# Placement of the last group's layer-2 output tile in the tail schedule of a four-layer GNN kernel

A Trainium2 kernel in Tile, reviewed for correctness before it was run.

## The reference

~~~python
import numpy as np
import jax
import jax.numpy as jnp
def _softmax(x, axis=-1):
    return jax.nn.softmax(x, axis=axis)
def _gelu(x):
    return jax.nn.gelu(x, approximate=True)
def _silu(x):
    return jax.nn.silu(x)
def _sigmoid(x):
    return jax.nn.sigmoid(x)
def _layernorm(x, axis=-1, eps=1e-5):
    m = jnp.mean(x, axis=axis, keepdims=True)
    v = jnp.var(x, axis=axis, keepdims=True)
    return (x - m) / jnp.sqrt(v + eps)
def _scatter_add(tgt, idx, src, axis=0):
    return tgt.at[idx].add(src)
def _segment_sum(src, seg, n):
    return jax.ops.segment_sum(src, seg, n)
kernel_name = 'mk_adj_resnorm_d4_adj_512_889e3e'
def setup_inputs(seed: int = 0):
    np.random.seed(seed)
    _w = jnp.asarray
    def _rec_inputs():
        import jax
        import jax.numpy as jnp
        _gk = jax.random.key(seed)
        x = -0.0003929 + 0.9999 * jax.random.normal(jax.random.fold_in(_gk, 1), (128, 128, 512), jnp.float32)
        _w = (1.0 + jnp.arange(128, dtype=jnp.float32)) ** -0.5
        _w = _w / _w.mean()
        _pij = jnp.clip(0.03125 * _w[:, None] * _w[None, :], 0.0, 1.0)
        _a = jax.random.uniform(jax.random.fold_in(_gk, 2), (128, 128)) < _pij
        _a = jnp.logical_or(_a, jnp.eye(128, dtype=bool))
        _af = _a.astype(jnp.float32)
        _af = _af * jax.random.uniform(jax.random.fold_in(_gk, 3), (128, 128), jnp.float32, 0.05, 1)
        adj = _af
        return x, adj
    x, adj = _rec_inputs()
    def _L0_gnn_setup():
        import jax, jax.numpy as jnp
        import numpy as np
        B, N, D, O = (8, 4096, 512, 512)
        key = jax.random.key(seed)
        k1, k2, k3, k4 = jax.random.split(key, 4)
        x = jax.random.normal(k1, (B, N, D), dtype=jnp.float32)
        adj = jax.random.uniform(k2, (N, N), dtype=jnp.float32)
        weight = jax.random.normal(k3, (D, O), dtype=jnp.float32) * 0.02
        bias = jax.random.normal(k4, (O,), dtype=jnp.float32) * 0.02
        return {'x': x, 'adj': adj, 'weight': weight, 'bias': bias}
    _L0_gnn_all = _L0_gnn_setup()
    _L0_gnn_in = {k: v for k, v in _L0_gnn_all.items() if k in ('weight', 'bias', )}
    del _L0_gnn_all
    def _L1_gnn_setup():
        import jax, jax.numpy as jnp
        import numpy as np
        B, N, D = (8, 2048, 512)
        key = jax.random.key(seed)
        k1, k2, k3, k4, k5 = jax.random.split(key, 5)
        neuron_states = jax.random.normal(k1, (B, N, D), dtype=jnp.float32)
        adjacency = jax.random.randint(k2, (N, N), 0, 2).astype(jnp.float32)
        scale = 1.0 / np.sqrt(D)
        Wq = jax.random.normal(k3, (D, D), dtype=jnp.float32) * scale
        Wk = jax.random.normal(k4, (D, D), dtype=jnp.float32) * scale
        Wv = jax.random.normal(k5, (D, D), dtype=jnp.float32) * scale
        return {'neuron_states': neuron_states, 'adjacency': adjacency, 'Wq': Wq, 'Wk': Wk, 'Wv': Wv}
    _L1_gnn_all = _L1_gnn_setup()
    _L1_gnn_in = {k: v for k, v in _L1_gnn_all.items() if k in ('Wq', 'Wk', 'Wv', )}
    del _L1_gnn_all
    def _L2_gnn_setup():
        import jax, jax.numpy as jnp
        import numpy as np
        ALPHA = 0.2
        key = jax.random.key(seed)
        k0, k1, k2, k3 = jax.random.split(key, 4)
        B, N, C, F = (64, 1024, 512, 512)
        x = jax.random.normal(k0, (B, N, C), dtype=jnp.float32)
        W = jax.random.normal(k1, (C, F), dtype=jnp.float32) * (1.414 / np.sqrt(C + F))
        a = jax.random.normal(k2, (2 * F, 1), dtype=jnp.float32) * (1.414 / np.sqrt(2 * F + 1))
        beta = jnp.ones((1,), dtype=jnp.float32)
        mask = (jax.random.uniform(k3, (N, N)) < 0.3).astype(jnp.float32)
        return {'x': x, 'W': W, 'a': a, 'beta': beta, 'mask': mask}
    _L2_gnn_all = _L2_gnn_setup()
    _L2_gnn_in = {k: v for k, v in _L2_gnn_all.items() if k in ('W', 'a', 'beta', )}
    del _L2_gnn_all
    def _L3_gnn_setup():
        import jax, jax.numpy as jnp
        import numpy as np
        key = jax.random.key(seed)
        k1, k2, k3, k4 = jax.random.split(key, 4)
        B, D, N = (4, 128, 512)
        scale = 1.0 / np.sqrt(2 * D)
        x = jax.random.normal(k1, (B, D, N), dtype=jnp.float32)
        W1 = jax.random.normal(k2, (D, D), dtype=jnp.float32) * scale
        W2 = jax.random.normal(k3, (D, D), dtype=jnp.float32) * scale
        b = jax.random.normal(k4, (D,), dtype=jnp.float32) * scale
        return {'x': x, 'W1': W1, 'W2': W2, 'b': b}
    _L3_gnn_all = _L3_gnn_setup()
    _L3_gnn_in = {k: v for k, v in _L3_gnn_all.items() if k in ('b', )}
    del _L3_gnn_all
    return {
        "x": x,
        "adj": adj,
        "L0_gnn_weight": _L0_gnn_in["weight"],
        "L0_gnn_bias": _L0_gnn_in["bias"],
        "L1_gnn_Wq": _L1_gnn_in["Wq"],
        "L1_gnn_Wk": _L1_gnn_in["Wk"],
        "L1_gnn_Wv": _L1_gnn_in["Wv"],
        "L2_gnn_W": _L2_gnn_in["W"],
        "L2_gnn_a": _L2_gnn_in["a"],
        "L2_gnn_beta": _L2_gnn_in["beta"],
        "L3_gnn_b": _L3_gnn_in["b"],
    }
def reference(x, adj, L0_gnn_weight, L0_gnn_bias, L1_gnn_Wq, L1_gnn_Wk, L1_gnn_Wv, L2_gnn_W, L2_gnn_a, L2_gnn_beta, L3_gnn_b):
    import jax
    import jax.numpy as jnp
    def _L0_gnn_ref(x, adj, weight, bias):
        import jax, jax.numpy as jnp
        import numpy as np
        B, N, D, O = (8, 4096, 512, 512)
        y = jnp.einsum('nm,bmd->bnd', adj, x)
        out = jnp.einsum('bnd,do->bno', y, weight) + bias
        return out
    def _L1_gnn_ref(neuron_states, adjacency, Wq, Wk, Wv):
        import jax, jax.numpy as jnp
        import numpy as np
        B, N, D = (8, 2048, 512)
        q = jnp.einsum('bnd,ed->bne', neuron_states, Wq)
        k = jnp.einsum('bnd,ed->bne', neuron_states, Wk)
        v = jnp.einsum('bnd,ed->bne', neuron_states, Wv)
        rel = jnp.einsum('bnd,bmd->bnm', q, k)
        rel = adjacency.T[None, :, :] * rel
        rel = rel / jnp.linalg.norm(rel, axis=2, keepdims=True)
        return jnp.einsum('bnm,bmd->bnd', rel, v)
    def _L2_gnn_ref(x, W, a, beta, mask):
        import jax, jax.numpy as jnp
        import numpy as np
        ALPHA = 0.2
        F_ = W.shape[1]
        h = jnp.einsum('bnc,cf->bnf', x, W)
        a1, a2 = (a[:F_, 0], a[F_:, 0])
        s1 = jnp.einsum('bnf,f->bn', h, a1)
        s2 = jnp.einsum('bnf,f->bn', h, a2)
        e = jax.nn.leaky_relu(s1[:, :, None] + s2[:, None, :], negative_slope=ALPHA)
        e = e * mask[None, :, :]
        att = jax.nn.softmax(e, axis=2)
        h_prime = jnp.einsum('bij,bjf->bif', att, h)
        return jax.nn.elu(h_prime + beta * h)
    def _L3_gnn_ref(x, W1, W2, b):
        import jax, jax.numpy as jnp
        import numpy as np
        A = jnp.einsum('od,bdn->bon', W1, x)
        C = jnp.einsum('od,bdn->bon', W2, x) + b[None, :, None]
        pre = A[:, :, None, :] + (C - A)[:, :, :, None]
        out = jnp.max(jax.nn.relu(pre), axis=-1)
        return out
    x = _layernorm(x + _L0_gnn_ref(x, adj, L0_gnn_weight, L0_gnn_bias), axis=-1)
    x = _layernorm(x + _L1_gnn_ref(x, adj, L1_gnn_Wq, L1_gnn_Wk, L1_gnn_Wv), axis=-1)
    x = _layernorm(x + _L2_gnn_ref(x, L2_gnn_W, L2_gnn_a, L2_gnn_beta, adj), axis=-1)
    x = _layernorm(x + _L3_gnn_ref(x, adj, adj, L3_gnn_b), axis=-1)
    return x
~~~

## The kernel before

This version deadlocked:

~~~text
DeadlockException: Deadlock detected!
Tile x3_31_16005 (needed by I-16006, InstTensorScalarPtr from kernel.py::18) is waiting for a slot of tag 'x3' of pool 'data' (bufs=2); all of that tag's slots are held by x3_29_15605, x3_30_15974.
Tile p_z_31_3_16033 (needed by I-16034, InstMatmult from kernel.py::18) is waiting for a slot of tag 'ps' of pool 'psum' (bufs=3); all of that tag's slots are held by p_a_29_1_15988, p_a_29_2_15990, p_a_29_3_16031.
If the tiles on a line above must be live at the same time, raise bufs= for their tag or give some of them another tag.
  line 820, in kernel: with _tile.TileContext(nc) as tc:
~~~

~~~python
from contextlib import ExitStack
import concourse.bass as bass
import concourse.tile as tile
from concourse import mybir
from concourse.masks import make_identity
from concourse._compat import with_exitstack
FP = mybir.dt.float32
AF = mybir.ActivationFunctionType
ALU = mybir.AluOpType
AX = mybir.AxisListType
EPS = 1e-5
ALPHA = 0.2
class InOrder:
    def __init__(self, tc, engine):
        self.tc, self.engine = tc, engine
    def __getattr__(self, name):
        op = getattr(self.engine, name)
        return lambda *args, **kw: self.tc.keep_in_program_order(op(*args, **kw))
@with_exitstack
def kernel_body(
    ctx: ExitStack,
    tc: tile.TileContext,
    x: bass.AP,
    adj: bass.AP,
    w0: bass.AP,
    bias0: bass.AP,
    wq: bass.AP,
    wk: bass.AP,
    wv: bass.AP,
    w2: bass.AP,
    a2: bass.AP,
    beta: bass.AP,
    b3: bass.AP,
    out: bass.AP,
):
    nc = tc.nc
    pe, dve, act, pool = (InOrder(tc, e) for e in (nc.tensor, nc.vector, nc.scalar, nc.gpsimd))
    sync = InOrder(tc, nc.sync)
    B, N, D = x.shape
    P = 128
    assert N == P and D % P == 0
    K = D // P
    Q = P // 32
    H = D // 2
    G = 4
    NG = B // G
    WARM = 8
    assert B % G == 0 and K == 4
    const = ctx.enter_context(tc.tile_pool(name="const", bufs=1))
    data = ctx.enter_context(tc.tile_pool(name="data", bufs=2))
    work = ctx.enter_context(tc.tile_pool(name="work", bufs=1))
    small = ctx.enter_context(tc.tile_pool(name="small", bufs=4))
    psum = ctx.enter_context(tc.tile_pool(name="psum", bufs=1, space=bass.MemoryType.PSUM))
    dram = ctx.enter_context(tc.tile_pool(name="dram", bufs=2, space=bass.MemoryType.DRAM))
    def bank(name):
        return psum.tile([P, D], FP, tag="ps", name=name, bufs=3)
    def on_all(row, n):
        return bass.AP(tensor=row.tensor, offset=row.offset, ap=[[0, P], [1, n]])
    adj_sb = const.tile([P, P], FP)
    nc.sync.dma_start(adj_sb, adj)
    x1, x2, x3 = {}, {}, {}
    def load(g):
        x1[g] = data.tile([P, G, D], FP, tag="x1", name=f"x1_{g}", bufs=3)
        if g == 0:
            for b in range(G):
                nc.sync.dma_start(x1[g][:, b, :], x[b])
                if b == 1:
                    nc.sync.dma_start(bias_sb, on_all(bias0, D))
        else:
            sync.dma_start(x1[g], x[g * G : (g + 1) * G].rearrange("b n d -> n b d"))
    bias_sb = const.tile([P, D], FP)
    load(0)
    w0_sb = const.tile([P, K, D], FP)
    nc.scalar.dma_start(w0_sb, w0.rearrange("(k p) f -> p k f", p=P))
    wq_sb = work.tile([P, K, D], FP, tag="tv", name="wq_sb")
    nc.sync.dma_start(wq_sb, wq.rearrange("(k p) f -> p k f", p=P))
    wk_sb = work.tile([P, K, D], FP, tag="c", name="wk_sb")
    nc.sync.dma_start(wk_sb, wk.rearrange("(k p) f -> p k f", p=P))
    wv_sb = work.tile([P, K, D], FP, tag="xB", name="wv_sb")
    nc.sync.dma_start(wv_sb, wv.rearrange("(k p) f -> p k f", p=P))
    w2_sb = const.tile([P, K, D], FP)
    nc.sync.dma_start(w2_sb, w2.rearrange("(k p) f -> p k f", p=P))
    a_sb = data.tile([P, 2, D], FP, tag="x3", name="a_sb")
    nc.sync.dma_start(a_sb.rearrange("p s d -> p (s d)"), on_all(a2, 2 * D))
    beta_sb = const.tile([P, 1], FP)
    nc.sync.dma_start(beta_sb, on_all(beta, 1))
    b3_sb = const.tile([P, 1], FP)
    nc.sync.dma_start(b3_sb, b3.rearrange("(p o) -> p o", o=1))
    bias_halves = {0: bias_sb[:, :H], 2: bias_sb[:, H:]}
    ident = const.tile([P, P], FP)
    make_identity(nc, ident)
    for tag, n in (("r0", 2), ("r12", 1)):
        for i in range(n):
            r = psum.tile([P, 2, H], FP, tag=tag, name=f"first_{tag}_{i}", bufs=n)
            pe.matmul(r, ident, ident[:, None, :].to_broadcast([P, G, P]), start=True, stop=True)
    mhalf = const.tile([P, G], FP)
    dve.memset(mhalf, -0.5)
    adjT = const.tile([P, P], FP)
    pt = bank("p_adjT")
    pe.transpose(pt[:, :P], adj_sb, ident)
    dve.tensor_copy(adjT, pt[:, :P])
    warm = bank("p_warm")
    for i in range(WARM):
        pe.matmul(warm[:, :P], ident, ident, start=True, stop=True)
    adj_b = adj_sb[:, None, :].to_broadcast([P, G, P])
    adjT_b = adjT[:, None, :].to_broadcast([P, G, P])
    m_qk = const.tile([P, K, D], FP)
    wvT = const.tile([P, K, D], FP)
    wa = psum.tile([P, 2, D], FP, tag="wa", name="wa")
    wa_sum = const.tile([P, 2], FP)
    beta_i = const.tile([P, P], FP)
    beta_b = beta_i[:, None, :].to_broadcast([P, G, P])
    def weight_blocks(at, key, w, keep=0, tag=None):
        def blk(kh, ch):
            return w[:, 2 * kh : 2 * kh + 2, H * ch : H * ch + H]
        t = {}
        def factor(i):
            if i == 0:
                home, args = (const, {}) if tag is None else (data, dict(tag=tag))
                u = home.tile([P, 3 + keep, 2, H], FP, name=f"t_{key}", **args)
                t.update({2: u[:, 0], 3: u[:, 1], 4: u[:, 2]})
                t[1] = u[:, 3] if keep else blk(0, 1)
                bw[key] = {
                    1: blk(0, 0), 2: blk(1, 0), 3: blk(1, 1), 4: t[4], 5: t[1], 6: t[2], 7: t[3],
                }
            to, left, op, right = (
                (3, blk(1, 1), ALU.subtract, blk(0, 1)),
                (2, t[3], ALU.add, blk(0, 0)),
                (4, blk(1, 0), ALU.subtract, t[2]),
                (1, blk(0, 1), ALU.subtract, blk(0, 0)),
            )[i]
            dve.tensor_tensor(t[to], left, right, op)
        for i in range(4):
            emit(at[i], factor, i)
    bw = {}
    def prepare_v(c):
        pv = bank(f"p_wv{c}")
        for e in range(K):
            pe.transpose(pv[:, e * P : (e + 1) * P], wv_sb[:, e, c * P : (c + 1) * P], ident)
        act.copy(wvT[:, c, :], pv)
    col = const.tile([P, 2, K], FP)
    def prepare_dots(k):
        for i in range(2):
            scr = work.tile([P, D], FP, tag="scr", name=f"scr_wa_{i}_{k}", bufs=2)
            dve.scalar_tensor_tensor(
                scr,
                w2_sb[:, k, :],
                1.0,
                a_sb[:, i, :],
                op0=ALU.mult,
                op1=ALU.mult,
                accum_out=col[:, i, k : k + 1],
            )
    def prepare_rows():
        for i in range(2):
            for k in range(K):
                pe.transpose(
                    wa[:, i, k * P : (k + 1) * P],
                    col[:, i, k : k + 1].to_broadcast([P, P]),
                    ident,
                )
    pieces = []
    def emit(at, f, *args):
        pieces.append((at, lambda: f(*args)))
    def each(at, f):
        for b in range(len(at)):
            emit(at[b], f, b)
    def row(at, step, n=G):
        return [at + i * step for i in range(n)]
    TABLE = dict(
        load=[-20], y=row(0.5, 1), y_sums=row(4.3, 0.5), y_w=row(7, 1, 7),
        stats0=row(14.4, 0.4), norm0=[16.2], apply0=row(16.8, 0.33),
        turn=row(21.4, 1), turn_blocks=row(18.4, 0.6),
        move=row(20.5, 0.1), x_sums=row(25.3, 0.5), m=row(28, 1, 7), scores=row(36.5, 1),
        masked=[39.95], squares=[40.4], turn_rel=[40.3],
        move_rel=row(41.2, 0.1), inverse=[42.5], v=row(42, 1, 7), attend=row(50.6, 1),
        residual=row(51.0, 1), dots=[51.7, 53.8, 54.9, 55.6], norm1=[54.6], scale=[57.2],
        apply1=row(65.4, 0.33),
        spread=[57.3], leaky=[62.6], weighted=[62.9], greatest=[63.9], exps=[64.0],
        divide=[65.2], turn_att=[68.6], with_beta=[69.0], turn_blocks_2=[65.7], move_2=[65.8], gather=row(71.5, 1),
        z_sums=row(75.3, 0.5), z_w=row(77, 1, 7), exp=[86.0, 87.0, 96.0, 99.6],
        elu=[86.4, 87.4, 96.8, 100.3], norm2=[101.4], apply2=row(102.4, 0.33),
        widen=[104.2, 104.9, 105.6, 106.3], top=[104.7, 105.4, 106.1, 106.8],
        norm3=[107.4], apply3=row(108.4, 0.33), store=[109.8],
    )
    FIRST = {
        0: dict(stats0=row(15.8, 0.02), norm0=[15.95], apply0=row(18.0, 0.1), turn=row(20.4, 0.3),
                dots=row(57.8, 0.1), scale=[58.9], spread=[61.6]),
        1: dict(y=row(-9.5, 0.3), y_sums=row(-4.0, 0.1), apply0=row(18.0, 0.1), turn=row(20.3, 0.3),
                x_sums=row(22.5, 0.5)),
    }
    LAST = {
        NG - 3: dict(
            exp=[0.8, 10.5, 13.0, 18.0], elu=[4.4, 12.3, 17.2, 20.9], norm2=[23.3],
            apply2=row(24.6, 0.8), squares3=row(28.0, 0.8), widen=[44.7, 54.9, 55.0, 59.3],
            top=[45.6, 58.77, 58.78, 61.05], norm3=[64.32], apply3=row(66.0, 0.8), store=[69.0],
        ),
        NG - 2: dict(
            scale=[4.2], apply1=row(4.5, 0.9), spread=[6.9], leaky=[7.4], weighted=[9.0],
            greatest=[11.5], exps=[12.2], divide=[14.6], turn_att=[18.35], with_beta=[19.6],
            gather=row(33.1, 0.9), z_sums=row(37.0, 0.05),
            z_w=[37.2, 38.9, 41.0, 42.7, 44.9, 46.6, 48.3], exp=[50.3, 51.0, 53.0, 57.0],
            elu=[51.95, 54.2, 58.8, 64.35], norm2=[66.6], apply2=row(67.9, 0.8),
            widen=[69.3, 70.2, 74.5, 77.3], top=[74.3, 74.9, 76.2, 77.7], stats3=row(75.7, 0.05),
            norm3=[75.95], apply3=row(79.0, 0.8), store=[82.0],
        ),
        NG - 1: dict(
            m=[0.0, 1.73, 3.46, 5.2, 7.4, 9.1, 10.8], scores=row(12.7, 0.9), masked=[16.4],
            squares=[17.2], turn_rel=[20.3], inverse=[19.0],
            v=[16.7, 18.4, 20.6, 22.3, 24.0, 25.8, 27.5],
            attend=row(29.4, 0.86), residual=row(30.4, 0.87), stats1=row(33.9, 0.1),
            norm1=[34.3], dots=row(34.4, 0.1), scale=[42.7], apply1=row(39.0, 0.8),
            spread=[44.0], leaky=[44.1], weighted=[45.6],
            greatest=[47.0], exps=row(48.0, 0.6), divide=row(48.7, 0.6),
            turn_att=row(49.2, 0.6), with_beta=row(49.7, 0.6), gather=[50.0, 50.9, 55.2, 59.6],
            z_w=[51.8, 56.1, 60.4, 63.9], exp=[55.3, 59.6, 63.9, 67.5],
            elu=[56.5, 62.0, 67.5, 70.9], norm2=[58.75, 64.3, 69.8, 73.2],
            apply2=[60.2, 65.8, 71.3, 74.7], widen=[67.45, 68.4, 73.4, 76.0],
            stats3=[61.1, 66.65, 74.1, 76.5], norm3=[62.0, 67.45, 74.2, 76.6],
            top=[69.86, 73.25, 75.5, 77.0],
            apply3=[70.9, 74.3, 76.4, 78.0], store=[71.8, 75.2, 77.3, 78.9],
        ),
    }
    SLOT = 2.48
    LAST_M = 28.0 * (NG - 1) + 28
    def times(g):
        t = {key: [28.0 * g + v for v in at] for key, at in TABLE.items()}
        t.update({key: [28.0 * g + v for v in at] for key, at in FIRST.get(g, {}).items()})
        t.update({key: [LAST_M + v / SLOT for v in at] for key, at in LAST.get(g, {}).items()})
        return t
    ORDER = (1, 2, 6, 5, 7, 3, 4)
    REGION = {1: 0, 6: 0, 7: 0, 4: 0, 2: 1, 5: 2, 3: 2}
    BLOCK = {1: (0, 0), 2: (0, 0), 6: (0, 1), 3: (0, 1), 5: (1, 1), 7: (1, 1), 4: (1, 0)}
    def left_factors(at, s, aT, tag, name, keep):
        def blk(nh, kh):
            return s[aT][:, 2 * kh : 2 * kh + 2, 2 * P * nh : 2 * P * (nh + 1)]
        def first():
            sums = work.tile([P, 3 + keep, 2, 2 * P], FP, tag=tag, name=f"s_{name}")
            s1, s2, s4 = (sums[:, i] for i in range(3))
            s3 = sums[:, 3] if keep else blk(1, 0)
            s["f"] = {1: blk(0, 0), 2: blk(0, 1), 3: s4, 4: blk(1, 1), 5: s1, 6: s2, 7: s3}
            pool.tensor_tensor(s1, blk(1, 0), blk(1, 1), ALU.add)
        emit(at[0], first)
        emit(at[1], lambda: pool.tensor_tensor(s["f"][6], s["f"][5], blk(0, 0), ALU.subtract))
        emit(at[2], lambda: pool.tensor_tensor(s["f"][7], blk(0, 0), blk(1, 0), ALU.subtract))
        emit(at[3], lambda: pool.tensor_tensor(s["f"][3], blk(0, 1), s["f"][6], ALU.subtract))
    def by_rows(p, a, b, first):
        for j in range(2):
            for k in range(2):
                pe.matmul(
                    p[:, j, :],
                    a[:, k, j * P : (j + 1) * P],
                    b[:, k, :],
                    start=(first and j == 0 and k == 0),
                    stop=(j == 1 and k == 1),
                    skip_group_check=True,
                )
    def by_columns(p, a, b, first):
        for c in range(2):
            for k in range(2):
                pe.matmul(
                    p[:, c, :],
                    b[:, k, c * P : (c + 1) * P],
                    a[:, k, :],
                    start=(first and c == 0 and k == 0),
                    stop=(c == 1 and k == 1),
                    skip_group_check=True,
                )
    def product(at, name, mul, s, w, c, fresh, begin=None, before=None, lead=0.7):
        r = {}
        def fill(where):
            r[where] = region(where)
            act.copy(r[where], before[where][:, None, :].to_broadcast([P, 2, H]))
        def region(where):
            return psum.tile(
                [P, 2, H],
                FP,
                tag="r0" if where == 0 else "r12",
                name=f"r{where}_{name}",
                bufs=2 if where == 0 else 1,
            )
        def step(i):
            if i == 1 and begin is not None:
                begin()
            where = REGION[i]
            first = i in (1, 2, 5)
            if first and before is not None and where in before:
                first = False
            elif first:
                r[where] = region(where)
            mul(r[where], s["f"][i], bw[w][i], first)
        def out(i):
            p, dst = r[REGION[i]], c(*BLOCK[i])
            if fresh and i in (1, 6, 5, 4):
                act.copy(dst, p)
            else:
                dve.tensor_tensor(dst, p, dst, ALU.add)
        for n, i in enumerate(ORDER):
            if before is not None and i in (1, 5):
                emit(at[n] - (0.7 if i == 5 else lead), fill, REGION[i])
            emit(at[n], step, i)
            emit(at[n] + 0.72, out, i)
    def rows_of(t):
        return lambda nh, ch: t()[:, 2 * nh : 2 * nh + 2, H * ch : H * ch + H]
    def stats(s, g, b, t):
        if b == 0:
            s["mv"] = small.tile([P, G, 2], FP, tag="mv", name=f"mv_{g}", bufs=6)
        st = small.tile([P, 6], FP, tag="st", name=f"st_{g}_{b}")
        dve.bn_stats(st, t)
        dve.bn_aggr(s["mv"][:, b, :], st)
    def norm(at, apply_at, s, g, t):
        n = G // len(at)
        def spread(i):
            sl = slice(i * n, i * n + n)
            ve = small.tile([P, n], FP, tag=f"ve{n}", name=f"ve_{g}_{i}")
            dve.tensor_scalar(ve, s["mv"][:, sl, 1], EPS, None, op0=ALU.add)
            s["r", i] = small.tile([P, n], FP, tag=f"rstd{n}", name=f"rstd_{g}_{i}")
            pool.tensor_tensor(s["r", i], ve, mhalf[:, sl], ALU.pow)
        def shift(i):
            sl = slice(i * n, i * n + n)
            s["nm", i] = small.tile([P, n], FP, tag=f"nmean{n}", name=f"nmean_{g}_{i}")
            dve.scalar_tensor_tensor(
                s["nm", i], s["mv"][:, sl, 0], -1.0, s["r", i], op0=ALU.mult, op1=ALU.mult
            )
        def apply(b):
            i, j = b // n, b % n
            act.activation(
                t()[:, b, :],
                t()[:, b, :],
                AF.Identity,
                bias=s["nm", i][:, j : j + 1],
                scale=s["r", i][:, j : j + 1],
            )
        each(at, spread)
        for i in range(len(at)):
            emit(apply_at[i * n] - 0.1, shift, i)
        each(apply_at, apply)
    def layer0(g, t):
        s = {}
        def aggregate(b):
            if b == 0:
                s["yT"] = work.tile([P, K, G * P], FP, tag="aT_yz", name=f"yT_{g}")
            p = bank(f"p_y_{g}_{b}")
            for k in range(K):
                pe.matmul(
                    p[:, k * P : (k + 1) * P],
                    x1[g][:, b, k * P : (k + 1) * P],
                    adjT,
                    start=True,
                    stop=True,
                )
            act.copy(
                s["yT"][:, :, b * P : (b + 1) * P], p.rearrange("p (k n) -> p k n", k=K)
            )
        if g > 0:
            emit(t["load"][0], load, g)
        each(t["y"], aggregate)
        left_factors(t["y_sums"], s, "yT", "s_yz", f"y_{g}", 0)
        product(
            t["y_w"],
            f"y_{g}",
            by_rows,
            s,
            "0",
            rows_of(lambda: x1[g]),
            False,
            before=bias_halves,
            lead=4.4 if g == 0 else 0.7,
        )
        each(t["stats0"], lambda b: stats(s, f"0_{g}", b, x1[g][:, b, :]))
        norm(t["norm0"], t["apply0"], s, f"0_{g}", lambda: x1[g])
    def layer1(g, t):
        s = {}
        def turn_blocks(b):
            if b == 0:
                s["xB"] = work.tile([P, Q, K, G, P // Q], FP, tag="xB", name=f"xB_{g}")
                s["xT"] = work.tile([P, K, G * P], FP, tag="aT_x", name=f"xT_{g}")
            dve.transpose(
                s["xB"][:, :, :, b, :].rearrange("p q k u -> p k q u"),
                x1[g][:, b, :].rearrange("p (k q u) -> p k q u", k=K, q=Q),
            )
        def move(a):
            n = P // Q
            for q in range(Q):
                sync.dma_start(
                    s["xT"][q * n : (q + 1) * n].rearrange("p k (b n) -> p (k b) n", b=G)[
                        :, :, a * n : (a + 1) * n
                    ],
                    s["xB"][a * n : (a + 1) * n, q].rearrange("p k b n -> p (k b) n"),
                )
        def turn(b):
            if b == 0:
                s["xT"] = work.tile([P, K, G * P], FP, tag="aT_x", name=f"xT_{g}")
            p = bank(f"p_xT_{g}_{b}")
            for k in range(K):
                pe.transpose(
                    p[:, k * P : (k + 1) * P], x1[g][:, b, k * P : (k + 1) * P], ident
                )
            act.copy(
                s["xT"][:, :, b * P : (b + 1) * P], p.rearrange("p (k n) -> p k n", k=K)
            )
        def begin_middle():
            s["tT"] = work.tile([P, K, G * P], FP, tag="tv", name=f"tT_{g}")
        def middle_block(nh, ch):
            return s["tT"][:, 2 * ch : 2 * ch + 2, 2 * P * nh : 2 * P * (nh + 1)]
        def scores(b):
            if b == 0:
                s["p"] = bank(f"p_rel_{g}")
            for k in range(K):
                pe.matmul(
                    s["p"][:, b * P : (b + 1) * P],
                    s["tT"][:, k, b * P : (b + 1) * P],
                    s["xT"][:, k, b * P : (b + 1) * P],
                    start=(k == 0),
                    stop=(k == K - 1),
                )
        def masked():
            s["rel"] = work.tile([P, G, P], FP, tag="rel", name=f"rel_{g}", bufs=2)
            dve.tensor_tensor(
                s["rel"], s["p"].rearrange("p (b n) -> p b n", b=G), adjT_b, ALU.mult
            )
        def squares():
            s["n2"] = small.tile([P, G], FP, tag="n2", name=f"n2_{g}")
            for b in range(G):
                scr = work.tile([P, P], FP, tag="sq", name=f"sq_{g}_{b}", bufs=2)
                act.activation(
                    scr, s["rel"][:, b, :], AF.Square, accum_out=s["n2"][:, b : b + 1]
                )
        def turn_rel():
            s["relB"] = work.tile([P, 2, Q, 2 * P // Q], FP, tag="relB", name=f"relB_{g}")
            s["relT"] = work.tile([P, 2, 2 * P], FP, tag="relT", name=f"relT_{g}")
            for b in range(G):
                dve.transpose(
                    s["relB"][:, b // 2].rearrange("p q (u j) -> p q u j", j=2)[:, :, :, b % 2],
                    s["rel"][:, b, :].rearrange("p (q u) -> p q u", q=Q),
                )
        def turn_last():
            p = bank(f"p_relT_{g}")
            for b in range(G):
                pe.transpose(p[:, b * P : (b + 1) * P], s["rel"][:, b, :], ident)
            s["relT"] = work.tile([P, 2, 2 * P], FP, tag="relT", name=f"relT_{g}")
            act.copy(
                s["relT"].rearrange("p h (n j) -> p h j n", j=2),
                p.rearrange("p (h j n) -> p h j n", h=2, j=2),
            )
        def move_rel(a):
            n = P // Q
            for q in range(Q):
                sync.dma_start(
                    s["relT"][q * n : (q + 1) * n, :, 2 * a * n : 2 * (a + 1) * n],
                    s["relB"][a * n : (a + 1) * n, :, q, :],
                )
        def inverse():
            s["rn"] = small.tile([P, G], FP, tag="rn", name=f"rn_{g}")
            pool.tensor_tensor(s["rn"], s["n2"], mhalf, ALU.pow)
        def begin_values():
            s["v"] = work.tile([P, G, D], FP, tag="tv", name=f"v_{g}")
        def attend(b):
            s["o", b] = bank(f"p_o1_{g}_{b}")
            pe.matmul(
                s["o", b],
                s["relT"][:, b // 2, :].rearrange("p (n j) -> p n j", j=2)[:, :, b % 2],
                s["v"][:, b, :],
                start=True,
                stop=True,
            )
        def residual(b):
            if b == 0:
                x2[g] = data.tile([P, G, D], FP, tag="x2", name=f"x2_{g}")
            dve.scalar_tensor_tensor(
                x2[g][:, b, :],
                s["o", b],
                s["rn"][:, b : b + 1],
                x1[g][:, b, :],
                op0=ALU.mult,
                op1=ALU.add,
            )
            if g < NG - 1:
                stats(s, f"1_{g}", b, x2[g][:, b, :])
        def dots(b):
            if b == 0:
                s["d"] = small.tile([P, 2, G], FP, tag="d12", name=f"d12_{g}")
            for i in range(2):
                scr = work.tile([P, D], FP, tag="scr", name=f"scr_{g}_{b}_{i}", bufs=2)
                dve.scalar_tensor_tensor(
                    scr,
                    x2[g][:, b, :],
                    1.0,
                    wa[:, i, :],
                    op0=ALU.mult,
                    op1=ALU.mult,
                    accum_out=s["d"][:, i, b : b + 1],
                )
        def scale_dots():
            for i in range(2):
                dve.scalar_tensor_tensor(
                    s["d"][:, i, :],
                    s["mv"][:, :, 0],
                    wa_sum[:, i : i + 1],
                    s["d"][:, i, :],
                    op0=ALU.mult,
                    op1=ALU.add,
                )
            dve.tensor_tensor(
                s["d"], s["d"], s["r", 0][:, None, :].to_broadcast([P, 2, G]), ALU.mult
            )
            s12[g] = s["d"]
        if g < 2:
            each(t["turn"], turn)
        else:
            each(t["turn_blocks"], turn_blocks)
            each(t["move"], move)
        left_factors(t["x_sums"], s, "xT", "s_x", f"x_{g}", 1)
        product(t["m"], f"m_{g}", by_columns, s, "m", middle_block, True, begin_middle)
        each(t["scores"], scores)
        emit(t["masked"][0], masked)
        emit(t["squares"][0], squares)
        if g < NG - 1:
            emit(t["turn_rel"][0], turn_rel)
            each(t["move_rel"], move_rel)
        else:
            emit(t["turn_rel"][0], turn_last)
        emit(t["inverse"][0], inverse)
        product(t["v"], f"v_{g}", by_rows, s, "v", rows_of(lambda: s["v"]), True, begin_values)
        each(t["attend"], attend)
        each(t["residual"], residual)
        if g == NG - 1:
            each(t["stats1"], lambda b: stats(s, f"1_{g}", b, x2[g][:, b, :]))
        each(t["dots"], dots)
        emit(t["scale"][0], scale_dots)
        norm(t["norm1"], t["apply1"], s, f"1_{g}", lambda: x2[g])
    s12 = {}
    def layer2(g, t):
        s = {}
        late = g >= NG - 2
        def spread():
            if late or g == 0:
                p = bank(f"p_s2_{g}")
                for b in range(G):
                    pe.transpose(
                        p[:, b * P : (b + 1) * P],
                        s12[g][:, 1, b : b + 1].to_broadcast([P, P]),
                        ident,
                    )
                s["s2"] = p.rearrange("p (b n) -> p b n", b=G)
            else:
                line = dram.tile([P, G], FP, tag="s2", name=f"s2d_{g}")
                sync.dma_start(line, s12[g][:, 1, :])
                wide = work.tile([P, P, G], FP, tag="s2", name=f"s2_{g}")
                sync.dma_start(
                    wide.rearrange("p n b -> p (n b)"),
                    line.rearrange("n b -> (n b)")[None, :].to_broadcast([P, P * G]),
                )
                s["s2"] = wide.rearrange("p n b -> p b n")
        def leaky():
            e = work.tile([P, G, P], FP, tag="e", name=f"e_{g}")
            dve.tensor_tensor(
                e,
                s["s2"],
                s12[g][:, 0, :, None].to_broadcast([P, G, P]),
                ALU.add,
            )
            dve.scalar_tensor_tensor(e, e, ALPHA, e, op0=ALU.mult, op1=ALU.max)
            s["e"] = e
        def weighted():
            pool.tensor_tensor(s["e"], s["e"], adj_b, ALU.mult)
        def greatest():
            s["nm"] = small.tile([P, G], FP, tag="nm", name=f"nm_{g}")
            dve.tensor_reduce(s["nm"], s["e"], AX.X, ALU.max, negate=True)
        def exps(i):
            if i == 0:
                s["sums"] = small.tile([P, G], FP, tag="sums", name=f"sums_{g}")
            for b in range(i * n, i * n + n):
                act.activation(
                    s["e"][:, b, :],
                    s["e"][:, b, :],
                    AF.Exp,
                    bias=s["nm"][:, b : b + 1],
                    accum_out=s["sums"][:, b : b + 1],
                )
        def divide(i):
            rs = small.tile([P, n], FP, tag=f"rs{n}", name=f"rs_{g}_{i}")
            dve.reciprocal(rs, s["sums"][:, i * n : i * n + n])
            if not late:
                for b in range(G):
                    e = s["e"][:, b, :]
                    dve.scalar_tensor_tensor(
                        e, e, rs[:, b : b + 1], beta_i, op0=ALU.mult, op1=ALU.add
                    )
                return
            e = s["e"][:, i * n : i * n + n, :]
            engine = pool if n == G else dve
            engine.tensor_tensor(e, e, rs[:, :, None].to_broadcast([P, n, P]), ALU.mult)
        def turn_att(i):
            if i == 0:
                s["p"] = bank(f"p_eT_{g}")
            for b in range(i * n, i * n + n):
                pe.transpose(s["p"][:, b * P : (b + 1) * P], s["e"][:, b, :], ident)
        def with_beta(i):
            if i == 0:
                s["eT"] = work.tile([P, G, P], FP, tag="eT", name=f"eT_{g}")
            dve.tensor_tensor(
                s["eT"][:, i * n : i * n + n, :],
                s["p"].rearrange("p (b n) -> p b n", b=G)[:, i * n : i * n + n, :],
                beta_b[:, i * n : i * n + n, :],
                ALU.add,
            )
        def turn_blocks():
            s["eB"] = work.tile([P, Q, G, P // Q], FP, tag="eB", name=f"eB_{g}")
            dve.transpose(
                s["eB"].rearrange("p q b u -> p b q u"),
                s["e"].rearrange("p b (q u) -> p b q u", q=Q),
            )
        def move():
            m = P // Q
            blocks = dram.tile([P, Q, G * m], FP, tag="eB", name=f"eBd_{g}")
            sync.dma_start(blocks, s["eB"].rearrange("p q b u -> p q (b u)"))
            eT = work.tile([P, Q, G, m], FP, tag="eT", name=f"eT_{g}")
            for q in range(Q):
                sync.dma_start(
                    eT[q * m : (q + 1) * m].rearrange("p a b u -> p a (b u)"),
                    blocks.rearrange("(a j) q n -> q j a n", a=Q)[q],
                )
            s["eT"] = eT.rearrange("p a b u -> p b a u")
        def gather(b):
            if b == 0:
                s["zT"] = work.tile([P, K, G * P], FP, tag="aT_yz", name=f"zT_{g}")
            p = bank(f"p_z_{g}_{b}")
            for k in range(K):
                pe.matmul(
                    p[:, k * P : (k + 1) * P],
                    x2[g][:, b, k * P : (k + 1) * P],
                    s["eT"][:, b, :],
                    start=True,
                    stop=True,
                )
            act.copy(
                s["zT"][:, :, b * P : (b + 1) * P], p.rearrange("p (k n) -> p k n", k=K)
            )
        def begin():
            s["c"] = work.tile([P, G, D], FP, tag="c", name=f"c_{g}")
            for b in range(G):
                s["c", b] = s["c"][:, b, :]
        def direct(b):
            s["c", b] = psum.tile([P, D], FP, tag="r0", name=f"c_{g}_{b}", bufs=2)
            for k in range(K):
                pe.matmul(
                    s["c", b],
                    s["zT"][:, k, b * P : (b + 1) * P],
                    w2_sb[:, k, :],
                    start=(k == 0),
                    stop=(k == K - 1),
                )
        def exp(b):
            s["m", b] = work.tile([P, D], FP, tag="m", name=f"m_{g}_{b}", bufs=3)
            act.activation(s["m", b], s["c", b], AF.Exp)
        def elu(b):
            if b == 0:
                x3[g] = data.tile([P, G, D], FP, tag="x3", name=f"x3_{g}")
            x = x3[g][:, b, :]
            dve.scalar_tensor_tensor(
                x, s["c", b], 0.0, x2[g][:, b, :], op0=ALU.max, op1=ALU.add
            )
            dve.scalar_tensor_tensor(x, s["m", b], 1.0, x, op0=ALU.min, op1=ALU.add)
            stats(s, f"2_{g}", b, x)
        n = G // len(t["exps"])
        emit(t["spread"][0], spread)
        emit(t["leaky"][0], leaky)
        emit(t["weighted"][0], weighted)
        emit(t["greatest"][0], greatest)
        each(t["exps"], exps)
        each(t["divide"], divide)
        if late:
            each(t["turn_att"], turn_att)
            each(t["with_beta"], with_beta)
        else:
            emit(t["turn_blocks_2"][0], turn_blocks)
            emit(t["move_2"][0], move)
        each(t["gather"], gather)
        if g < NG - 1:
            left_factors(t["z_sums"], s, "zT", "s_yz", f"z_{g}", 0)
            product(t["z_w"], f"z_{g}", by_rows, s, "2", rows_of(lambda: s["c"]), True, begin)
        else:
            each(t["z_w"], direct)
        each(t["exp"], exp)
        each(t["elu"], elu)
        norm(t["norm2"], t["apply2"], s, f"2_{g}", lambda: x3[g])
    def layer3(g, t):
        s = {}
        def widen(b):
            s["a", b] = bank(f"p_a_{g}_{b}")
            pe.matmul(s["a", b], adjT, x3[g][:, b, :], start=True, stop=True)
        def squares(b):
            if b == 0:
                for key in ("sq", "sum", "top", "r"):
                    s[key] = small.tile([P, G], FP, tag=f"l3_{key}", name=f"{key}_{g}", bufs=2)
            scr = work.tile([P, D], FP, tag="scr3", name=f"scr3_{g}_{b}")
            act.activation(scr, x3[g][:, b, :], AF.Square, accum_out=s["sq"][:, b : b + 1])
        def top(b):
            x = x3[g][:, b, :]
            mx = small.tile([P, 1], FP, tag="mx", name=f"mx_{g}_{b}")
            dve.tensor_reduce(mx, s["a", b], AX.X, ALU.max)
            tp = s["top"][:, b : b + 1]
            act.activation(tp, mx, AF.Relu, bias=b3_sb)
            act.activation(x, x, AF.Identity, bias=tp, accum_out=s["sum"][:, b : b + 1])
        def spread(i):
            sl = slice(i * n, i * n + n)
            s["mean", i] = small.tile([P, n], FP, tag=f"l3_mean{n}", name=f"mean3_{g}_{i}")
            dve.tensor_scalar(s["mean", i], s["sum"][:, sl], -1.0 / D, None, op0=ALU.mult)
            d = small.tile([P, n], FP, tag=f"l3_d{n}", name=f"d3_{g}_{i}")
            dve.tensor_tensor(d, s["mean", i], s["top"][:, sl], ALU.add)
            dve.scalar_tensor_tensor(d, d, -1.0, d, op0=ALU.mult, op1=ALU.mult)
            dve.tensor_scalar(s["sq"][:, sl], s["sq"][:, sl], 1.0 / D, EPS, op0=ALU.mult, op1=ALU.add)
            dve.tensor_tensor(d, d, s["sq"][:, sl], ALU.add)
            pool.tensor_tensor(s["r"][:, sl], d, mhalf[:, sl], ALU.pow)
        def shift(i):
            sl = slice(i * n, i * n + n)
            dve.tensor_tensor(s["mean", i], s["mean", i], s["r"][:, sl], ALU.mult)
        def apply(b):
            x = x3[g][:, b, :]
            act.activation(
                x,
                x,
                AF.Identity,
                bias=s["mean", b // n][:, b % n : b % n + 1],
                scale=s["r"][:, b : b + 1],
            )
        def store(i):
            for b in range(i * n, i * n + n):
                sync.dma_start(out[g * G + b], x3[g][:, b, :])
        def spread_early(i):
            sl = slice(i * n, i * n + n)
            ve = small.tile([P, n], FP, tag=f"ve{n}", name=f"ve3_{g}_{i}")
            dve.tensor_scalar(ve, s["mv"][:, sl, 1], EPS, None, op0=ALU.add)
            s["r", i] = small.tile([P, n], FP, tag=f"l3_r{n}", name=f"r3_{g}_{i}")
            pool.tensor_tensor(s["r", i], ve, mhalf[:, sl], ALU.pow)
        def top_late(b):
            if b == 0:
                s["top"] = small.tile([P, G], FP, tag="l3_top", name=f"top_{g}", bufs=2)
            mx = small.tile([P, 1], FP, tag="mx", name=f"mx_{g}_{b}")
            dve.tensor_reduce(mx, s["a", b], AX.X, ALU.max)
            tp = s["top"][:, b : b + 1]
            dve.tensor_scalar(tp, mx, b3_sb, 0.0, op0=ALU.add, op1=ALU.max)
        def shift_late(i):
            sl = slice(i * n, i * n + n)
            s["mean", i] = small.tile([P, n], FP, tag=f"l3_mean{n}", name=f"mean3_{g}_{i}")
            m = s["mean", i]
            dve.tensor_tensor(m, s["mv"][:, sl, 0], s["top"][:, sl], ALU.add)
            dve.tensor_tensor(m, s["top"][:, sl], m, ALU.subtract)
            dve.tensor_tensor(m, m, s["r", i], ALU.mult)
        def apply_late(b):
            x = x3[g][:, b, :]
            act.activation(
                x,
                x,
                AF.Identity,
                bias=s["mean", b // n][:, b % n : b % n + 1],
                scale=s["r", b // n][:, b % n : b % n + 1],
            )
        n = G // len(t["store"])
        each(t["widen"], widen)
        if g < NG - 2:
            squared = t.get("squares3", [v - 0.1 for v in t["widen"]])
            each(squared, squares)
            each(t["top"], top)
            each(t["norm3"], spread)
            for i in range(len(t["norm3"])):
                emit(t["apply3"][i * n] - 0.1, shift, i)
            each(t["apply3"], apply)
        else:
            each(t["stats3"], lambda b: stats(s, f"3_{g}", b, x3[g][:, b, :]))
            each(t["norm3"], spread_early)
            each(t["top"], top_late)
            for i in range(len(t["norm3"])):
                emit(t["top"][i * n + n - 1] + 0.01, shift_late, i)
            each(t["apply3"], apply_late)
        each(t["store"], store)
    emit(
        6.0,
        lambda: dve.tensor_tensor(
            bias_halves[2], bias_halves[2], bias_halves[0], ALU.subtract
        ),
    )
    weight_blocks(row(-1, 0), "0", w0_sb)
    weight_blocks([11.85, 11.86, 12.85, 12.86], "k", wk_sb, 1, "x2")
    qk = {"qT": wq_sb}
    left_factors(row(12.0, 0.1), qk, "qT", "s_x", "q", 1)
    product(row(14, 1, 7), "qk", by_rows, qk, "k", rows_of(lambda: m_qk), True)
    weight_blocks([19.8, 19.81, 20.9, 20.91], "m", m_qk)
    each(row(21.0, 0.1), prepare_v)
    each([29.8, 30.4, 34.0, 34.5], prepare_dots)
    emit(34.9, lambda: dve.tensor_scalar(beta_i, ident, beta_sb, None, op0=ALU.mult))
    weight_blocks(row(36.0, 1.0), "v", wvT)
    emit(49.0, prepare_rows)
    emit(57.76, lambda: dve.tensor_reduce(wa_sum, wa, AX.X, ALU.add, negate=True))
    weight_blocks(row(72.3, 0.1), "2", w2_sb, 1)
    for g in range(NG):
        for layer in (layer0, layer1, layer2, layer3):
            layer(g, times(g))
    for _, f in sorted(pieces, key=lambda p: p[0]):
        f()
_INS = ['x', 'adj', 'L0_gnn_weight', 'L0_gnn_bias', 'L1_gnn_Wq', 'L1_gnn_Wk', 'L1_gnn_Wv',
        'L2_gnn_W', 'L2_gnn_a', 'L2_gnn_beta', 'L3_gnn_b']
_OUTS = [((128, 128, 512), 'float32')]
def kernel(**inputs):
    import numpy as _np
    import concourse.bacc as _bacc
    import concourse.tile as _tile
    from concourse import mybir as _mybir
    from concourse.bass_utils import run_bass_kernel_spmd as _run
    nc = _bacc.Bacc("TRN2", target_bir_lowering=False, num_devices=1)
    arrays, args = {}, []
    for name in _INS:
        a = _np.ascontiguousarray(inputs[name])
        arrays[f"in_{name}_dram"] = a
        args.append(nc.dram_tensor(f"in_{name}_dram", a.shape, _mybir.dt.from_np(a.dtype), kind="ExternalInput").ap())
    for i, (shape, dtype) in enumerate(_OUTS):
        dt = _mybir.dt.from_np(_np.dtype(dtype))
        args.append(nc.dram_tensor(f"out_{i}_dram", shape, dt, kind="ExternalOutput").ap())
    with _tile.TileContext(nc) as tc:
        kernel_body(tc, *args)
    r = _run(nc, [arrays], core_ids=[0])
    got = tuple(r.results[0][f"out_{i}_dram"] for i in range(len(_OUTS)))
    return got[0]
~~~

## The change

The kernel runs four graph layers with residual layernorms over 32 groups of four batches. Every piece of work is emitted at a hand-chosen time, and each engine is kept in program order. In the tail, the last group's `x3` tile starts while the two groups before it still hold both `x3` slots. The change gives that one tile the `work` slot of tag `xB`, which group 31 no longer needs after its block transposes, so three `x3` tiles can be live without more SBUF.

~~~diff
--- before.py
+++ after.py
@@ -655,9 +655,12 @@
             s["m", b] = work.tile([P, D], FP, tag="m", name=f"m_{g}_{b}", bufs=3)
             act.activation(s["m", b], s["c", b], AF.Exp)
         def elu(b):
             if b == 0:
-                x3[g] = data.tile([P, G, D], FP, tag="x3", name=f"x3_{g}")
+                if g < NG - 1:
+                    x3[g] = data.tile([P, G, D], FP, tag="x3", name=f"x3_{g}")
+                else:
+                    x3[g] = work.tile([P, G, D], FP, tag="xB", name=f"x3_{g}")
             x = x3[g][:, b, :]
             dve.scalar_tensor_tensor(
                 x, s["c", b], 0.0, x2[g][:, b, :], op0=ALU.max, op1=ALU.add
             )
~~~

## The check

The check is the build for the chip, then a run in the instruction-level simulator with its race detector on. The run must end, and the outputs must be finite and agree with the reference within bounds. The ways it can end:

A. it passes
B. a data race: two accesses to the same memory (SBUF, PSUM or DRAM) that nothing orders, a PSUM bank conflict among them
C. a semaphore race: a wait that different increments can meet, or an increment or clear that is not ordered with a wait and can change what the wait sees
D. deadlock or hang: instructions wait on each other for ever, whether the build finds the cycle, the simulator stops, or the run times out
E. NaN or inf turns up in an output or on the way
F. wrong values: finite, but they differ from the reference by more than the check allows
G. a read of memory that was never written or still holds another tile's data, or an access out of bounds
H. the build refuses the kernel: no space, an operand or instruction that the hardware rules do not allow, or a check of the builder such as low-precision accumulation
I. the chip stops the program with an error

## The review, before the run

Times below are the `LAST` table's own units after `LAST_M`. The 0.72 slot offset of `out` is about 1.79 of them. Engines stay in program order, so a slot cycle needs an allocation whose tag is full of tiles still to be used later in that order.

**The old cycle.** `elu(0)` of group 31 is at 56.5. Group 29 frees its `x3` slot only at `store` 69.0, behind `top` at 58.77 to 61.05, which follows 56.5 on VectorE. With `x3_31` out of that tag, only `x3_29` and `x3_30` remain for two slots.

**Tag `xB`, one slot.** This placement deserves the least trust. Its previous tile is `xB_31`, written by `turn_blocks` at slots 886.4 to 888.2 and read by the `move` DMAs from 888.5. Slot time 896 is `LAST_M`, and `x3_31` is first written at about 918.8. All accesses of `xB_31` precede that write, and the tile release orders the DMA reads before it. No later `xB` tile exists. Both shapes hold 2048 fp32 per partition, so the slot does not grow.

**Tag `ps`, three banks, past the old stall.**
- `p_a_29_1` (54.9) and `p_a_29_2` (55.0) are live when `p_z_31_2` comes at 55.2. That makes three, and the last is freed by its own copy.
- `top` at 58.77 and 58.78 frees two before `p_a_29_3` (59.3) and `p_z_31_3` (59.6).
- `p_a_31_0` (67.45), `p_a_31_1` (68.4) and `p_a_30_0` (69.3) make three. `top` 69.86 precedes `p_a_30_1` at 70.2.
- 73.25 precedes `p_a_31_2` at 73.4, and 74.3 precedes `p_a_30_2` at 74.5.
- 74.9 and 75.5 precede 76.0, and 76.2 precedes 77.3. Never more than three.

**Tag `r0`, two banks.** `r0_z_30` ends at about 50.1. `direct` allocates at 51.8, 56.1, 60.4 and 63.9, while `elu` frees at 56.5, 62.0, 67.5 and 70.9. At most two are live.

**Tag `m`, three slots.** At most `m_30_2`, `m_31_0` or `m_30_3`, plus one more. At the 67.5 tie, the stable sort puts `exp(3)` before `elu(2)`; two are live.

**Small tags.**
- `mv`: four live of six.
- `rstd1`, `nmean1`, `l3_r1` and `l3_mean1`: four tiles for four slots.
- `l3_top` has two slots. `top_29` ends at `norm3` 64.32, before `top_31` (69.86) and `top_30` (74.3).

**Order of data for group 31.**
- `gather` 50.0, 50.9, 55.2, 59.6 precedes `z_w` 51.8, 56.1, 60.4, 63.9. `exp` and `elu` follow for each b.
- `norm2` 58.75 to 73.2, `apply2` 60.2 to 74.7 and `stats3` 61.1 to 76.5 follow in order.
- `widen` 67.45 to 76.0 reads normalised `x3`. `top`, `shift_late`, `apply3` and `store` follow in order for each b.
- Every slice of `x3_31` is written by `elu(b)` before it is read.
- `zT_31` takes `aT_yz` at 50.0; `zT_30` is last read at 48.3.

**Group 30.** For each batch, `apply2` (67.9 to 70.3) precedes `widen`. `stats3` (75.7 to 75.85) and `norm3` (75.95) precede `shift_late` at about 77.72.

**Space.** The tags sum to roughly 209,000 bytes per partition, against about 208 KiB usable (the Trainium skill, "SBUF — State Buffer"). The change adds nothing. A third `x3` buffer of 8 KiB would not have fitted. PSUM is 3 + 2 + 1 + 2 banks, which is all eight.

**Numerics.** No arithmetic changes. The bias seeds in `fill` rely on written bits that the first `pe.matmul(r, ident, ...)` calls and full-bank products leave set; `direct` also covers its whole bank. The max over nodes in layer 3 reduces to a per-row constant because both weights are `adj`. One level of fp32 block products should stay close to the reference.

What remains is an ordering effect in the scheduler that program order does not show, or tolerance.

Chances: A 0.87, B 0.02, C 0.01, D 0.05, E 0.01, F 0.02, G 0.01, H 0.01, I 0.00.

Forecast: A.

## The result

The version passed the check. It also gave the right result on a Trainium2 chip.

## Why

**What the earlier run decides.** The earlier build named `x3_31` waiting for tag `x3`, held by `x3_29` and `x3_30`. It also named `p_z_31_3` waiting for `ps`, held by three `p_a_29` tiles.

In code order the first writes of `x3_29` (4.4) and `x3_30` (51.95) come before the waiter, `elu(0)` of group 31, at 56.5 on VectorE. The last use of `x3_29` is `store` at 69.0, which needs `top` of group 29 at 58.77, 58.78 and 61.05. Those reductions sit behind 56.5 in VectorE's kept order. So VectorE waited for a release that needed its own later work.

The `ps` line followed from this: the three `p_a_29` banks are freed by the same `top` calls. Only the home of `x3_31` changed, and the check then passed.

**The new slot.** `x3[g] = work.tile([P, G, D], FP, tag="xB", name=f"x3_{g}")` takes the single `xB` slot.
- Its previous tile, `xB_31`, is written by `turn_blocks` at slots 886.4 to 888.2 and read by the `move` DMAs at 888.5 to 888.8.
- `x3_31` is first written at 896 + 56.5 / 2.48, about 918.8, and nothing takes `xB` later.
- The wait therefore points only at work emitted earlier. Tile's release makes the VectorE write wait for the DMA reads to complete.

Both shapes hold 2048 fp32 per partition, so the slot does not grow.

**The three `ps` banks.** From 54.9 on, in code order, no request comes while three earlier tiles still have uses ahead:
- `p_z_31_2` (55.2) is freed by its own copy.
- `top` at 58.77 and 58.78 precedes `p_a_29_3` (59.3) and `p_z_31_3` (59.6).
- Later, 69.86 precedes 70.2, 73.25 precedes 73.4, and 74.3 precedes 74.5.

The margins are narrow. Had `top` of group 31's second batch (73.25) been emitted after its third `widen` (73.4), `p_a_31_1`, `p_a_30_0` and `p_a_30_1` would have filled the tag. The writer would then wait on a later reader. Whether that closes into a deadlock was not run.

**A slip in the choice of tag.** Tag `c` also has one slot of this size. It holds `c_30`, which `elu` of group 30 reads at 51.95, 54.2, 58.8 and 64.35. With `x3_31` in `c`, VectorE at 56.5 would wait for its own reads at 58.8 and 64.35, the same kind of cycle as before. Not run.

**Contents.** `elu(b)` writes slice b of `x3_31` in full before `stats`, `apply2`, `widen` and `apply3` read it. No old bytes of `xB_31` are read, and no arithmetic changed.

**Not settled.** A third `x3` buffer would add 8 KiB to a count of about 209,000 bytes; that it would not fit is arithmetic, not run. The result gives no error margin against the reference, and it does not show how much time the kernel takes.

## On a chip

The Trainium skill, "PSUM — Partial Sum Buffer", says that the PSUM written-bits that an earlier kernel left on the core persist across executes. Here the code addresses that with the first `pe.matmul(r, ident, ...)` calls, each of which writes a full bank and so sets its bits before `fill` seeds any of them; that the two `first_r0` tiles take the two different `r0` banks is left to Tile and was not checked. The reported chip run gave the right result.

## The review in hindsight

The review was right. Two steps decided it. It located the old cycle in program order: `store` at 69.0 lies "behind `top` at 58.77 to 61.05, which follows 56.5 on VectorE". It then placed the last reads of `xB_31` (slots 888.5 on) before the first write of `x3_31` (about 918.8).

It also did not stop at the tile that the message named first. It carried the `ps` count past the old stall to 77.3, where a second cycle could have hidden behind the first.

One count is loose: "`mv`: four live of six". By the tables, the tail from 51.95 on has at most three, such as those of `2_30`, `2_31` and `3_31` between 61.1 and 67. The error is on the safe side and changes nothing.

## What to carry to other kernels

When engines are kept in program order, test each slot request by one question: is the last use of the tile it replaces emitted earlier? Where the answer is no, the wait points forward, and it must be checked whether the later use depends on the waiting engine. When a tile moves to another tag to break a deadlock, check the new tag's last reader, its later tiles and its size. Then go on counting the other tags beyond the point where the old build stopped.
